# A change to a kernel

A Trainium2 kernel in Tile. Each change is traced through the code before it is run; then its result is given, and at the end why.

## The inputs

From the reference program:

~~~python
kernel_name = 'mk_adj_ffn_d1_adj_256_b60fc5'
~~~

The reference program's inputs, by name, type and shape:

~~~text
x: float32 [4096, 256]
adj: float32 [4096, 4096]
L0_gnn_neigh_W: float32 [256, 256]
L0_gnn_lin_W: float32 [256, 512]
L0_ffn_ln1_w: float32 [256]
L0_ffn_ln2_w: float32 [256]
L0_ffn_wq: float32 [256, 256]
L0_ffn_wk: float32 [128, 256]
L0_ffn_wv: float32 [128, 256]
L0_ffn_wo: float32 [256, 256]
L0_ffn_router_w: float32 [8, 256]
L0_ffn_w1: float32 [8, 682, 256]
L0_ffn_w2: float32 [8, 256, 682]
L0_ffn_w3: float32 [8, 682, 256]
~~~

## The kernel

This version passes the check below. Parts that the changes do not touch are left out, as marked.

~~~python
from contextlib import ExitStack
import concourse.bass as bass
import concourse.tile as tile
from concourse import mybir
from concourse.masks import make_identity, make_causal_mask
from concourse._compat import with_exitstack
F32 = mybir.dt.float32
I32 = mybir.dt.int32
SP = mybir.EngineType.SP
AF = mybir.ActivationFunctionType
ALU = mybir.AluOpType
AX = mybir.AxisListType
PSUM = bass.MemoryType.PSUM
P = 128
N = 4096
C = 256
NB = 8
TB = 4
NH, NKV, HD = 4, 2, 64
HEAD_ORDER = (0, 2, 1, 3)
NE = 8
HID = 682
NF = 5
TAIL = HID - NF * P
T0 = 64
ORDER = (3, 0, 4, 1, 5, 2, 6, 7)
# ... lines 27 to 30 left out
GR = 256
SM = 128
NA = -((NE * (GR - 1) - 2 * (N - 512)) // GR)
NW = -((NE * (GR - 1) - 2 * N) // GR)
# ... lines 35 to 37 left out
TURNS = list(range(ALONE)) + [
    g for _, g in sorted(
        ((g - first + 0.5) / (end - first), g)
        for first, end in ((ALONE, NW - LAST), (NW, NG)) for g in range(first, end)
    )
] + list(range(NW - LAST, NW))
PADS = 512 + SM
REG = N + SM
ROW = C + 1 + NE
@with_exitstack
def fast_kernel(
    ctx: ExitStack,
    tc: tile.TileContext,
    x: bass.AP,
    adj: bass.AP,
    neigh_w: bass.AP,
    lin_t: bass.AP,
    wqkv: bass.AP,
    wo_t: bass.AP,
    router_t: bass.AP,
    ln1: bass.AP,
    ln2: bass.AP,
    w13: bass.AP,
    w2: bass.AP,
    cos: bass.AP,
    sin: bass.AP,
    out: bass.AP,
    flag: bass.AP,
):
    nc = tc.nc
    ctx.enter_context(tc.manual_schedule())
    const = ctx.enter_context(tc.tile_pool(name="const", bufs=1))
# ... lines 70 to 73 left out
    nc.gpsimd.affine_select(
        out=tri, in_=tri, pattern=[[1, P]], compare_op=ALU.is_gt, fill=0.0,
        base=0, channel_multiplier=-1,
    )
    ones = const.tile([P, P], F32, name="ones")
    nc.gpsimd.memset(ones, 1.0)
    run = [const.tile([P, NE], F32, name=f"run{b}") for b in range(NB + 1)]
# ... lines 81 to 87 stand in the diff
    half = const.tile([P, TB, 1], F32, name="half")
    nc.gpsimd.memset(half, -0.5)
    experts = const.tile([P, TB, NE], F32, name="experts")
    for e in range(NE):
        nc.gpsimd.memset(experts[:, :, e : e + 1], float(e))
    wo_sb = const.tile([P, 2, C], F32, name="wo_sb")
# ... lines 94 to 121 left out
    def power(dst, src, scale, eps):
        nc.gpsimd.tensor_scalar(dst, src, scale, eps, op0=ALU.mult, op1=ALU.add)
# ... lines 124 to 130 left out
    kvp = kv_scope.enter_context(tc.tile_pool(name="kv", bufs=1))
    kT = [kvp.tile([P, 512], F32, name=f"kT{b}") for b in range(NB)]
    vv = [kvp.tile([P, TB, NKV * HD], F32, name=f"vv{b}") for b in range(NB)]
    def rotated(pool, b, t, hT, pj, ro, r2, cs, sn):
# ... lines 135 to 151 left out
        sq = r2.rearrange("p h s d -> p h (s d)")
# ... lines 153 to 164 left out
    with (
        tc.tile_pool(name="gw", bufs=1) as gw,
        tc.tile_pool(name="adjs", bufs=4) as adjs,
        tc.tile_pool(name="gx", bufs=2) as gx,
        tc.tile_pool(name="g_acc", bufs=4, space=PSUM) as p_acc,
        tc.tile_pool(name="g_tr", bufs=2, space=PSUM) as p_tr,
        tc.tile_pool(name="g_pj", bufs=2, space=PSUM) as p_pj,
    ):
# ... lines 173 to 221 left out
                tr = p_tr.tile([P, 2, 2, P], F32, tag="tr", name="tr")
# ... lines 223 to 236 left out
        inputs, turned = {}, {}
        def normed_x(b):
            stats(gx, b)
            power(rstd[b], mv[b][:, :, 1:2], 1.0, EPS_LN)
            inputs[b] = gx.tile([P, TB, C], F32, tag="f", name=f"f_{b}")
# ... lines 242 to 244 left out
        def turned_x(b):
            turned[b] = gx.tile([P, 2, 512], F32, tag="fT", name=f"fT_{b}")
# ... lines 247 to 282 left out
        def qkv(b):
            made = {}
            def norm():
# ... lines 286 to 292 left out
            def turn():
                made["hT"] = gx.tile([P, 2, 512], F32, tag="fT", name=f"hT_{b}")
                transposed(made["h0"], made["hT"], ln1_sb)
            def rotate(t):
                pj = p_pj.tile([P, 512], F32, tag="pj", name=f"pq_{b}_{t}")
                ro, r2 = (
                    gx.tile([P, 6, 2, HD // 2], F32, tag=tag, name=f"{tag}_{b}_{t}")
                    for tag in ("ro", "r2")
                )
                i = b * TB + t
                rotated(
                    gx, b, t, made["hT"], pj, ro, r2, cos_sb[:, i, None, :], sin_sb[:, i, None, :]
                )
                made[t] = ro
            def turn_heads(t):
                tr = p_tr.tile([P, 2, 2, P], F32, tag="tr", name=f"trq_{b}_{t}")
                heads(b, t, made.pop(t), tr)
            return {
                0: [norm], 1: [turn], 2: [lambda: rotate(0)], 3: [lambda: rotate(1)],
                4: [lambda: turn_heads(0), lambda: rotate(2)],
                5: [lambda: turn_heads(1), lambda: rotate(3)],
                6: [lambda: turn_heads(2), lambda: turn_heads(3)],
# ... lines 315 to 325 left out
        steps = {
# ... lines 327 to 332 left out
        steps[3].append(load_rest)
        aggregate(0, steps)
        for b in range(1, NB):
            aggregate(b, qkv(b - 1))
# ... lines 337 to 347 stand in the diff
        puts = []
        def scores(b, p, s):
            sb, i = divmod(s, TB)
            off = i * P if sb == b else 0
            w = 512 - off
            ps = p_sc.tile([P, 2, 512], F32, tag="sc", name=f"sc_{b}_{p}_{s}")
            for j in range(2):
                hd = slice(j * HD, (j + 1) * HD)
                nc.tensor.matmul(
                    ps[:, j, :w], kT[sb][hd, i * P : (i + 1) * P], qT[b][hd, p, off:],
                    start=True, stop=True,
                )
            pt = sp.tile([P, 2, 512], F32, tag="pt", name=f"pt_{b}_{p}_{s}")
            nc.scalar.activation(pt[:, :, :w], ps[:, :, :w], AF.Exp, scale=HD ** -0.5)
            if sb == b:
                nc.gpsimd.affine_select(
                    out=pt[:, :, 0:P], in_=pt[:, :, 0:P], pattern=[[0, 2], [1, P]],
# ... lines 365 to 389 stand in the diff
            for j in range(2):
                nc.tensor.matmul(
                    den[j * HD : (j + 1) * HD, :], ones[:, 0:HD], total[:, j, :],
                    start=True, stop=True,
# ... lines 394 to 422 stand in the diff
            if b == ORDER[-1]:
                free(put, "first sums", "the tokens of the first groups are others")
# ... lines 425 to 431 stand in the diff
                        tr[:, c, t, :], x2[:, 2 * h + t, c * P : (c + 1) * P], ident
                    )
            for c in range(2):
# ... lines 435 to 437 left out
                    AF.Copy, scale=ln2_sb[:, c : c + 1],
                )
# ... lines 440 to 446 stand in the diff
        def over(v):
            return v.to_broadcast([P, TB, NE])
# ... lines 449 to 455 stand in the diff
                        ps[32 * t : 32 * (t + 1), :], router_sb[:, c, :],
                        qT[b][:, c, t * P : (t + 1) * P],
# ... lines 458 to 469 stand in the diff
            top = small("r_top", b, 1)
            nc.vector.tensor_reduce(top, pr, AX.X, ALU.max)
# ... lines 472 to 474 left out
        def choose(b):
            pr = picks[b][1]
            tot = small("r_tot", b, 1)
            nc.vector.tensor_reduce(tot, pr, AX.X, ALU.add)
            nc.vector.reciprocal(tot, tot)
            nc.vector.tensor_mul(pr, pr, over(tot))
            def best(tag, but=None):
                m = small(f"r_m{tag}", b, 1)
                nc.vector.tensor_reduce(m, pr, AX.X, ALU.max)
                cand = small("r_cand", b)
                nc.vector.tensor_tensor(cand, pr, over(m), op=ALU.is_lt)
                nc.vector.scalar_tensor_tensor(
                    cand, cand, float(2 * NE), experts, op0=ALU.mult, op1=ALU.add
                )
                if but is not None:
                    nc.vector.scalar_tensor_tensor(
                        cand, but, float(4 * NE), cand, op0=ALU.mult, op1=ALU.add
                    )
                i = small("r_i", b, 1)
                nc.vector.tensor_reduce(i, cand, AX.X, ALU.min)
                oh = small(f"r_oh{tag}", b)
                nc.vector.tensor_tensor(oh, experts, over(i), op=ALU.is_equal)
                return m, oh
            m1, oh1 = best("1")
            nc.vector.scalar_tensor_tensor(pr, oh1, -4.0, pr, op0=ALU.mult, op1=ALU.add)
            m2, oh2 = best("2", oh1)
            den = small("r_den", b, 1)
            nc.vector.scalar_tensor_tensor(den, m1, 1e-9, m2, op0=ALU.add, op1=ALU.add)
            nc.vector.reciprocal(den, den)
            took = small("r_took", b)
            nc.vector.tensor_add(took, oh1, oh2)
            chosen[b] = oh1, oh2, m1, m2, den, took
        def place(b):
# ... lines 508 to 520 stand in the diff
            for t in range(TB):
                to = run[k + 1] if t == TB - 1 else place[:, t + 1, :]
                nc.vector.tensor_add(to, place[:, t, :], counts[:, 1, t, :])
            nc.vector.tensor_add(place, place, counts[:, 0])
            slots = ax.tile([P, 2, TB, 1], I32, tag="r_slots", name=f"slots_{b}")
            for i, oh in ((0, oh1), (1, oh2)):
                at = small("r_at", b)
                nc.vector.tensor_mul(at, oh, place)
                sl = small(f"r_sl{i}", b, 1)
                nc.vector.tensor_reduce(sl, at, AX.X, ALU.add)
# ... lines 531 to 534 left out
            nc.vector.tensor_mul(row[:, :, C + 1 : ROW], oh1, over(den))
            chosen[b] = slots
        def scaled(b, t):
            row = flats[b]
            x2 = row[:, t, 0:C]
            nc.gpsimd.tensor_scalar(x2, x2, picks[b][0][:, t], None, op0=ALU.mult)
            nc.gpsimd.iota(
                row[:, t, C : C + 1].bitcast(I32), pattern=[[0, 1]],
                base=b * 512 + t * P, channel_multiplier=1,
            )
# ... lines 545 to 548 left out
        gap = ax.tile([P, 1], F32, name="gap", bufs=1)
        def scatter(b, t, k):
            nc.gpsimd.memset(gap, 0.0)
            put = nc.gpsimd.indirect_dma_start(
                out=lists[:, :],
                out_offset=bass.IndirectOffsetOnAxis(ap=chosen[b][:, k, t, :], axis=0),
                in_=flats[b][:, t, :], in_offset=None,
            )
            free(put, "rows", "no two rows have the same place")
            join(put, "rows")
            if b == ORDER[-1]:
                free(put, "first reads", "the rows of the first groups are others")
# ... lines 561 to 583 stand in the diff
            def scales():
                stats(ax, b)
                var = mv[b][:, :, 1:2]
                power(rstd[b], var, 1.0, EPS_LN)
                power(both[b], var, *BOTH)
            def norm():
                made["h0"] = ax.tile([P, TB, ROW], F32, tag="row", name="h0_l")
                for t in range(TB):
# ... lines 592 to 598 stand in the diff
                            tr[:, c, t, :], made["h0"][:, 2 * h + t, c * P : (c + 1) * P], ident
                        )
                for c in range(2):
                    nc.scalar.activation(
                        made["hT"][:, c, h * 2 * P : (h + 1) * 2 * P],
                        tr[:, c].rearrange("p t i -> p (t i)"),
                        AF.Copy, scale=ln1_sb[:, c : c + 1],
# ... lines 606 to 640 stand in the diff
                qk2 = ax.tile([1, 2, 2], F32, tag="qk2", name="qk2", bufs=1)
                nc.vector.tensor_mul(
                    qk2, top[:, 0:4].rearrange("o (p j) -> o p j", j=2),
                    top[:, None, 4:6].to_broadcast([1, 2, 2]),
                )
                most = ax.tile([1, 1], F32, tag="most", name="most", bufs=1)
                nc.vector.tensor_reduce(most, qk2.rearrange("o p j -> o (p j)"), AX.X, ALU.max)
                nc.vector.tensor_scalar(most, most, 64.0 * LIMIT * LIMIT, None, op0=ALU.is_le)
# ... lines 649 to 663 stand in the diff
                t, pattern=[[step, n]], base=first, channel_multiplier=0,
                allow_small_or_imprecise_dtypes=True,
            )
            return t
        limits = {size: step_iota(f"limits{size}", N // size, 0, size) for size in (GR, SM)}
        groups = step_iota("groups", NG - NW, 0, 1)
        starts = {size: step_iota(f"starts{size}", NG - NW, 0, size) for size in (GR, SM)}
        base = eg.tile([P, NE + 1], F32, name="base")
        nc.gpsimd.iota(
            base, pattern=[[REG, NE + 1]], base=0, channel_multiplier=0,
            allow_small_or_imprecise_dtypes=True,
        )
        table = eg.tile([P, 2, NG], I32, name="table")
        pads_at = eg.tile([P, NE], I32, name="pads_at")
        mine = eg.tile([P, NG, NE], F32, name="mine")
        def make_table(b, whole, g0, n):
            size = GR if whole else SM
            most = N // size
            k = f"{g0}"
            left = eg.tile([P, NE], F32, tag="left", name="left" + k)
            nc.vector.tensor_sub(left, run[b], base[:, 0:NE])
            if whole:
                nc.vector.tensor_scalar(left, left, float(1 - size), None, op0=ALU.add)
            more = eg.tile([P, NE, most], F32, tag="more", name="more" + k)
            nc.vector.tensor_tensor(
                more, left[:, :, None].to_broadcast([P, NE, most]),
                limits[size][:, None, :].to_broadcast([P, NE, most]), op=ALU.is_gt,
            )
            ng = eg.tile([P, NE, 1], F32, tag="ng", name="ng" + k)
            nc.vector.tensor_reduce(ng, more, AX.X, ALU.add)
            ngf = ng.rearrange("p e o -> p (e o)")
            ends = eg.tile([P, NE], F32, tag="ends", name="ends" + k)
            nc.vector.tensor_tensor_scan(
                ends, ones[:, 0:NE], ngf, 0.0, op0=ALU.mult, op1=ALU.add
            )
            past = eg.tile([P, n, NE], F32, tag="past", name="past" + k)
            nc.vector.tensor_tensor(
                past, ends[:, None, :].to_broadcast([P, n, NE]),
                groups[:, 0:n, None].to_broadcast([P, n, NE]), op=ALU.is_le,
            )
            skip = eg.tile([P, NE], F32, tag="skip", name="skip" + k)
            nc.vector.tensor_sub(skip, base[:, 1 : NE + 1], base[:, 0:NE])
            nc.vector.scalar_tensor_tensor(
                skip, ngf, float(-size), skip, op0=ALU.mult, op1=ALU.add
            )
            which = eg.tile([P, n, 1], F32, tag="which", name="which" + k)
            nc.vector.tensor_reduce(which, past, AX.X, ALU.add)
            skips = eg.tile([P, n, NE], F32, tag="skips", name="skips" + k)
            nc.vector.tensor_mul(skips, past, skip[:, None, :].to_broadcast([P, n, NE]))
            first = eg.tile([P, n, 1], F32, tag="first", name="first" + k)
            nc.vector.tensor_reduce(first, skips, AX.X, ALU.add)
            ff = first.rearrange("p g o -> p (g o)")
            nc.vector.scalar_tensor_tensor(
                ff, ff, base[:, 0:1], starts[size][:, 0:n], op0=ALU.add, op1=ALU.add
            )
            nc.vector.tensor_scalar_min(ff, ff, float(NE * REG))
# ... lines 720 to 726 left out
            nc.vector.tensor_scalar(
                own[:, :, 0:1], past[:, :, 0:1], -1.0, 1.0, op0=ALU.mult, op1=ALU.add
            )
            if whole:
                nc.vector.tensor_scalar_min(ends, ends, float(n))
                nc.vector.tensor_sub(left[:, 1:NE], ends[:, 1:NE], ends[:, 0 : NE - 1])
                nc.vector.tensor_copy(left[:, 0:1], ends[:, 0:1])
                nc.vector.scalar_tensor_tensor(
                    base[:, 0:NE], left, float(size), base[:, 0:NE], op0=ALU.mult, op1=ALU.add
                )
        def entry(t, most):
            return nc.values_load(
                t, engines=[SP], min_val=0, max_val=most,
                skip_runtime_bounds_check_because="the lists are as long as the tokens are many",
            )
        def write_pads(b):
            nc.vector.tensor_copy(pads_at, run[b])
# ... lines 744 to 750 stand in the diff
        tails = [eg.tile([P, GR], F32, name=f"tail{n}") for n in range(2)]
        for t in tails:
            nc.gpsimd.memset(t, 0.0)
        at13 = (qT_all[:, 0 : 2 * W13], qT_all[:, 2 * W13 : 4 * W13], res_all[:, 0 : 2 * W13])
        W2 = (NF + 1) * C
# ... lines 756 to 761 left out
        w2s = [a.rearrange("p (k c) -> p k c", k=NF + 1) for a in at2]
        rows, hidden_of, inputs_of, expert_of = {}, {}, {}, {}
        def halves(i):
            return HALF if i < NW else 1
        def load13(k):
            i = TURNS[k]
            expert_of[i] = entry(table[0:1, 1, i : i + 1], NE - 1)
            nc.sync.dma_start(
                w13s[k % 3], w13[bass.ds(expert_of[i], 1)].rearrange("o p c w -> p (o c) w")
            )
        def load2(k):
            i = TURNS[k]
            nc.sync.dma_start(
                w2s[k % 3],
                w2[bass.ds(expert_of.pop(i), 1)].rearrange("o p k c -> p (o k) c"),
            )
        def load_rows(k):
            i = TURNS[k]
            n = halves(i)
            at = entry(table[0:1, 0, i : i + 1], NE * REG - (GR if i < NW else 0))
            r = ex.tile([P, HALF, ROW], F32, tag="rows", name=f"rows_{i}", bufs=5)
            get = nc.sync.dma_start(
                r[:, 0:n, :], lists[bass.ds(at, n * P), :].rearrange("(h p) c -> p h c", p=P)
            )
            if i < NA:
                free(get, "late writes", "the rows of the first groups are whole by then")
                join(get, "first reads")
            rows[i] = r
# ... lines 790 to 796 stand in the diff
                        tr[:, c, h, :], rows[i][:, h, c * P : (c + 1) * P], ident
                    )
            xT = ex.tile([P, 2, n * P], F32, tag="xT", name=f"xT_{i}")
# ... lines 800 to 805 left out
        def hidden(k, step=None):
            i = TURNS[k]
            n = halves(i) * P
            w13_sb, xT = w13s[k % 3], inputs_of.pop(i)
            hT = ex.tile([P, NF, n], F32, tag="hT", name=f"hT_{i}")
            for q in range(0, NF + 1, 2):
                ps = p_sc.tile([P, 2, 2, GR], F32, tag="sc", name=f"h_{i}_{q}")[:, :, :, 0:n]
                for m in range(2 * q, min(2 * q + 4, 2 * NF + 1)):
                    for c in range(2):
                        nc.tensor.matmul(
                            ps[:, m % 2, m // 2 - q, :], w13_sb[:, c, m * P : (m + 1) * P],
                            xT[:, c, :], start=(c == 0), stop=(c == 1),
                        )
                both = 2 if q + 1 < NF else 1
                si = ax.tile([P, 2, n], F32, tag="rden", name=f"si_{i}_{q}")
                nc.scalar.activation(si[:, 0:both, :], ps[:, 0, 0:both, :], AF.Silu)
                nc.vector.tensor_mul(
                    hT[:, q : q + both, :], si[:, 0:both, :], ps[:, 1, 0:both, :]
                )
                if step and q < NF - 1:
                    step()
            nc.scalar.activation(si[T0 : T0 + TAIL, 1, :], ps[0:TAIL, 0, 1, :], AF.Silu)
            tail = tails[k % 2][:, 0:n]
            nc.vector.tensor_mul(
                tail[T0 : T0 + TAIL, :], si[T0 : T0 + TAIL, 1, :], ps[T0 : T0 + TAIL, 0, 1, :]
            )
            hidden_of[i] = (hT, tail)
        def combine(k):
# ... lines 834 to 836 left out
            hT, tail = hidden_of.pop(i)
            r = rows.pop(i)
            pick = ex.tile([P, n, NE], F32, tag="pick", name=f"pick_{i}")
            nc.vector.tensor_mul(
                pick, r[:, 0:n, C + 1 : ROW], mine[:, i : i + 1, :].to_broadcast([P, n, NE])
# ... lines 842 to 852 stand in the diff
                for q in range(NF + 1):
                    nc.tensor.matmul(
                        ps[h if last else 0][:, h, :],
                        hT[:, q, cols] if q < NF else tail[:, cols],
                        w2_sb[:, q, :], start=(q == 0), stop=(q == NF),
                    )
            for h in range(0 if last else n):
                products(h)
            for h in range(n):
                if last:
                    products(h)
                nc.vector.tensor_scalar(
                    y[:, h, :], ps[h if last else 0][:, h, :], gt[:, h], None, op0=ALU.mult
                )
                nc.gpsimd.memset(gap, 0.0)
                put = nc.gpsimd.indirect_dma_start(
                    out=(acc_dram if k < NG - LAST else out)[:, :],
                    out_offset=bass.IndirectOffsetOnAxis(
                        ap=r[:, h, C : C + 1].bitcast(I32), axis=0
                    ),
                    in_=y[:, h, :], in_offset=None, compute_op=ALU.add,
# ... lines 874 to 878 left out
                if i < NA:
                    free(put, "last x", "the tokens of the first groups are others")
                    join(put, "first sums")
        def begin_experts():
            make_table(NB - 1, True, 0, NA)
            write_pads(NB - 1)
            for i in range(4):
                load_rows(i)
# ... lines 887 to 921 stand in the diff
        prepare(0)
        for k in range(NG):
            if k + 2 < NG:
# ... lines 925 to 932 left out
            if k == NG - LAST:
                nc.sync.dma_start(out, acc_dram[0:N, :])
# ... lines 935 to 941 left out
def general_kernel(
    ctx: ExitStack,
    tc: tile.TileContext,
    x: bass.AP,
    adj: bass.AP,
    neigh_w: bass.AP,
    lin_t: bass.AP,
    wqkv: bass.AP,
    wo_t: bass.AP,
    router_t: bass.AP,
    ln1: bass.AP,
    ln2: bass.AP,
    w13: bass.AP,
    w2: bass.AP,
    cos: bass.AP,
    sin: bass.AP,
    out: bass.AP,
):
    nc = tc.nc
    const = ctx.enter_context(tc.tile_pool(name="z_const", bufs=1))
# ... lines 962 to 972 left out
    wo_sb = const.tile([P, 2, C], F32, name="z_wo_sb")
# ... lines 974 to 995 left out
    def rms_scale(pool, src, b):
        ss = pool.tile([P, TB], F32, tag="ss", name=f"z_ss_{b}")
        for t in range(TB):
            sq = pool.tile([P, C], F32, tag="sq", name=f"z_sq_{b}_{t}")
# ... lines 1000 to 1006 left out
    kvp = kv_scope.enter_context(tc.tile_pool(name="z_kv", bufs=1))
    kT = [kvp.tile([P, 512], F32, name=f"z_kT{b}") for b in range(NB)]
    vv = [kvp.tile([P, TB, NKV * HD], F32, name=f"z_vv{b}") for b in range(NB)]
    with (
        tc.tile_pool(name="z_gw", bufs=1) as gw,
        tc.tile_pool(name="z_adjs", bufs=4) as adjs,
        tc.tile_pool(name="z_gx", bufs=2) as gx,
        tc.tile_pool(name="z_g_acc", bufs=4, space=PSUM) as p_acc,
        tc.tile_pool(name="z_g_tr", bufs=2, space=PSUM) as p_tr,
        tc.tile_pool(name="z_g_pj", bufs=2, space=PSUM) as p_pj,
    ):
# ... lines 1018 to 1050 left out
                tr = p_tr.tile([P, 2, 2, P], F32, tag="tr", name="z_tr")
# ... lines 1052 to 1102 left out
        def qkv(b):
# ... lines 1104 to 1112 left out
            hT = gx.tile([P, 2, 512], F32, tag="fT", name=f"z_hT_{b}")
# ... lines 1114 to 1138 left out
                tr = p_tr.tile([P, 2, 2, P], F32, tag="tr", name=f"z_trq_{b}_{t}")
# ... lines 1140 to 1152 left out
    with (
        tc.tile_pool(name="z_sp", bufs=4) as sp,
        tc.tile_pool(name="z_ax", bufs=2) as ax,
        tc.tile_pool(name="z_a_sc", bufs=3, space=PSUM) as p_sc,
        tc.tile_pool(name="z_a_tr", bufs=2, space=PSUM) as p_tr,
        tc.tile_pool(name="z_a_av", bufs=2, space=PSUM) as p_av,
        tc.tile_pool(name="z_a_ms", bufs=1, space=PSUM) as p_ms,
    ):
        probs, dens, avs, ys, flats = {}, {}, {}, {}, {}
        n_copies = [0]
        def scores(t, p):
            b, tt = divmod(t, TB)
            if p == 0:
                dens[t] = ax.tile([P, NH], F32, tag="den", name=f"z_den_{t}", bufs=3)
            s_sb = [sp.tile([P, N], F32, tag="s", name=f"z_s_{t}_{p}_{j}") for j in range(2)]
            mx = [ax.tile([P, NB + 2], F32, tag=f"mx{j}", name=f"z_mx_{t}_{p}_{j}") for j in range(2)]
            n = 0
            for sb in range(b + 1):
                w = 512 if sb < b else (tt + 1) * P
                pss = []
                for j in range(2):
                    ps = p_sc.tile([P, 512], F32, tag="sc", name=f"z_sc_{t}_{p}_{j}_{sb}")
                    hd = slice(j * HD, (j + 1) * HD)
                    nc.tensor.matmul(
                        ps[:, :w], qT[b][hd, p, tt * P : (tt + 1) * P], kT[sb][hd, :w],
                        start=True, stop=True,
                    )
                    pss.append(ps)
                whole = w if sb < b else w - P
                for j in range(2):
                    if whole:
                        nc.vector.tensor_scalar(
                            s_sb[j][:, sb * 512 : sb * 512 + whole], pss[j][:, :whole],
                            HD ** -0.5, None, op0=ALU.mult, op1=ALU.max,
                            accum_out=mx[j][:, n : n + 1],
                        )
                    if sb == b:
                        diag = s_sb[j][:, t * P : (t + 1) * P]
                        nc.vector.scalar_tensor_tensor(
                            diag, pss[j][:, whole:w], HD ** -0.5, mask,
                            op0=ALU.mult, op1=ALU.add,
                        )
                        m = n + bool(whole)
                        nc.vector.tensor_reduce(mx[j][:, m : m + 1], diag, AX.X, ALU.max)
                n += bool(whole)
            for j in range(2):
                neg = ax.tile([P, 1], F32, tag=f"neg{j}", name=f"z_neg_{t}_{p}_{j}")
                nc.vector.tensor_reduce(neg, mx[j][:, : n + 1], AX.X, ALU.max, negate=True)
                h = p + 2 * j
                nc.scalar.activation(
                    s_sb[j][:, : (t + 1) * P], s_sb[j][:, : (t + 1) * P], AF.Exp,
                    bias=neg, accum_out=dens[t][:, h : h + 1],
                )
            probs[t, p] = s_sb
        def values(t, p):
# ... lines 1208 to 1213 left out
            def transposes(u):
                j, sb = u
                k = TB if sb < b else tt + 1
                tr = p_tr.tile([P, TB, P], F32, tag="tr", name=f"z_trp_{t}_{p}_{j}_{sb}")
# ... lines 1218 to 1220 left out
                pt = ax.tile([P, TB, P], F32, tag="pt", name=f"z_pt_{t}_{p}_{j}_{sb}", bufs=3)
# ... lines 1222 to 1227 left out
            def products(u):
                j, sb = u
                pt = pts.pop(u)
# ... lines 1231 to 1242 left out
            if p == 1:
                if tt == 0:
                    ys[b] = ax.tile([P, TB, NH, HD], F32, tag="y", name=f"z_y_{b}", bufs=1)
                rden = ax.tile([P, NH, 1], F32, tag="rden", name=f"z_rden_{t}")
# ... lines 1247 to 1250 left out
        def project(b):
            y = ys.pop(b).rearrange("p t h d -> p t (h d)")
            x2 = ax.tile([P, TB, C], F32, tag="x2", name=f"z_x2_{b}", bufs=1)
            for t in range(TB):
                layernorm(x2[:, t, :], b, t)
            for h in range(2):
                tr = p_tr.tile([P, 2, 2, P], F32, tag="tr", name=f"z_try_{b}_{h}")
                for t in range(2):
                    for c in range(2):
                        nc.tensor.transpose(
                            tr[:, t, c, :], y[:, 2 * h + t, c * P : (c + 1) * P], ident
                        )
                yT = ax.tile([P, 2, 2, P], F32, tag="pt", name=f"z_yT_{b}_{h}", bufs=3)
                nc.scalar.copy(yT, tr)
                ps = p_ms.tile([P, 2, C], F32, tag="ms", name=f"z_po_{b}_{h}")
                for t in range(2):
                    for c in range(2):
                        nc.tensor.matmul(
                            ps[:, t, :], yT[:, t, c, :], wo_sb[:, c, :],
                            start=(c == 0), stop=(c == 1),
                        )
                nc.vector.tensor_add(
                    x2[:, 2 * h : 2 * h + 2, :], x2[:, 2 * h : 2 * h + 2, :], ps
                )
            nc.gpsimd.tensor_add(res[b], res[b], x2)
            ri = rms_scale(ax, x2, b)
            for t in range(TB):
                nc.gpsimd.tensor_scalar(
                    x2[:, t, :], x2[:, t, :], ri[:, t : t + 1], None, op0=ALU.mult
                )
            flats[b] = x2
        def route(b):
            x2 = flats.pop(b)
            flatT = qT[b]
            for h in range(2):
                tr = p_tr.tile([P, 2, 2, P], F32, tag="tr", name=f"z_trf_{b}_{h}")
# ... lines 1287 to 1297 left out
            lg = p_ms.tile([P, TB, NE], F32, tag="ms", name=f"z_lg_{b}")
# ... lines 1299 to 1304 left out
            def small(tag, n=NE):
                return ax.tile([P, TB, n], F32, tag=tag, name=f"z_{tag}_{b}", bufs=1)
# ... lines 1307 to 1341 left out
        later = {}
# ... lines 1343 to 1356 left out
    with (
        tc.tile_pool(name="z_ew", bufs=2) as ew,
        tc.tile_pool(name="z_ex", bufs=2) as ex,
        tc.tile_pool(name="z_e_h", bufs=6, space=PSUM) as p_h,
        tc.tile_pool(name="z_e_y", bufs=2, space=PSUM) as p_y,
    ):
# ... lines 1363 to 1369 left out
        def hidden(e, b):
            w13_sb = weights[e][0]
            hT = ex.tile([P, NF + 1, 512], F32, tag="hT", name=f"z_hT_{e}_{b}")
            def product(m):
                ps = p_h.tile([P, 512], F32, tag="h", name=f"z_h_{e}_{b}_{m}")
# ... lines 1375 to 1393 left out
        def combine(e, b, hT):
            w2_sb = weights[e][1]
            for h in range(2):
                ps = p_y.tile([P, 2, C], F32, tag="y", name=f"z_ye_{e}_{b}_{h}")
# ... lines 1398 to 1414 left out
        before = None
        for e in range(NE):
            for b in range(NB):
                if b == 1 and e + 1 < NE:
                    load(e + 1)
                hT = hidden(e, b)
                if before is not None:
                    combine(*before)
                before = (e, b, hT)
# ... lines 1424 to 1438 left out
def _layout(i):
# ... lines 1440 to 1449 left out
    last = 2 * NF * P
# ... lines 1451 to 1494 left out
~~~

## The check

Each version is built for the chip and then run in the instruction-level simulator with its race detector on. The run must end, and the outputs must be finite and agree with the reference within bounds. A version can fail by a data race, a semaphore race, a deadlock, NaN or inf, wrong values, a read of memory that it has not written, or a refusal by the build. The simulator fills memory that was never written with NaN and refuses most reads of bytes that still belong to an earlier tile. Tile gives a tile its slot at its first write; tiles of one tag take their slots in the order in which the code first writes them, while other ready work may be reordered; a deadlock over slots is found when the kernel is built. The race detector takes semaphore waits and drains, with what follows from them, as order. Queue order serves between TensorE's matmuls and transposes, except in the row-tile case below; on another engine it does not order a compute instruction's write after an earlier compute instruction's read, whatever the distance. It also counts as data races, when nothing orders them, two engines on one PSUM bank and 32-partition quadrant, reads included; two matmuls from different row tiles of one tiling mode into one bank and quadrant; and two Pool instructions in which different Q7 cores both read or both write the same 16 partitions, the cores being counted from each operand's start partition. A wait on an engine's compute instruction covers its earlier compute instructions. Most reads of SBUF or PSUM bytes last written under another tensor's name are refused, padding included.

## Change 1, to the kernel above

~~~diff
--- before.py
+++ after.py
@@ -81,7 +81,7 @@
     for e in range(NE):
         nc.gpsimd.memset(run[0][:, e : e + 1], float(e * REG))
     lists = tc.dram_tile([NE * REG + SM, ROW], F32, name="lists")
-    acc_dram = tc.dram_tile([N + PADS, C], F32, name="acc_dram")
+    acc_dram = tc.dram_tile([N + SM, C], F32, name="acc_dram")
     acc_blocks = acc_dram[0:N, :].rearrange("(b t p) c -> b p t c", t=TB, p=P)
     norms = const.tile([P, 6], F32, name="norms")
     nc.gpsimd.memset(norms, 0.0)
@@ -337,11 +337,10 @@
     with (
         tc.tile_pool(name="eg", bufs=1) as eg,
         tc.tile_pool(name="ex", bufs=2) as ex,
-        tc.tile_pool(name="sp", bufs=6) as sp,
+        tc.tile_pool(name="sp", bufs=9) as sp,
         tc.tile_pool(name="ax", bufs=2) as ax,
-        tc.tile_pool(name="a_sc", bufs=2, space=PSUM) as p_sc,
-        tc.tile_pool(name="a_y", bufs=2, space=PSUM) as p_y,
-        tc.tile_pool(name="a_tr", bufs=1, space=PSUM) as p_tr,
+        tc.tile_pool(name="a_sc", bufs=3, space=PSUM) as p_sc,
+        tc.tile_pool(name="a_y", bufs=1, space=PSUM) as p_y,
         tc.tile_pool(name="a_ms", bufs=1, space=PSUM) as p_ms,
     ):
         probs, sums, accs, ys, flats, chosen, squares, picks = ({} for _ in range(8))
@@ -365,25 +364,33 @@
                     compare_op=ALU.is_ge, fill=0.0, base=0, channel_multiplier=-1,
                 )
             probs[b, p, s] = pt
+        def totals(b, p, s):
+            off = max(s - TB * b, 0) * P
+            pt = probs[b, p, s]
+            if s == 0:
+                sums[b, p] = ax.tile([P, 2, 512], F32, tag="sum", name=f"sum_{b}_{p}")
+                if b == 0:
+                    nc.vector.tensor_copy(sums[b, p], pt)
+                return
+            before = probs[b, p, 0] if s == 1 and b else sums[b, p]
+            nc.vector.tensor_add(
+                sums[b, p][:, :, off:], before[:, :, off:], pt[:, :, : 512 - off]
+            )
         def values(b, p, s):
             sb, i = divmod(s, TB)
             off = i * P if sb == b else 0
-            w = 512 - off
             pt = probs.pop((b, p, s))
             if s == 0:
                 accs[b, p] = p_y.tile([P, 512], F32, tag="y", name=f"ya_{b}_{p}")
-                sums[b, p] = ax.tile([P, 2, 512], F32, tag="sum", name=f"sum_{b}_{p}")
-                nc.vector.tensor_copy(sums[b, p], pt)
-            else:
-                nc.vector.tensor_add(
-                    sums[b, p][:, :, off:], sums[b, p][:, :, off:], pt[:, :, :w]
-                )
             for j in range(2):
                 hd = slice(j * HD, (j + 1) * HD)
                 nc.tensor.matmul(
-                    accs[b, p][hd, off:], vv[sb][:, i, hd], pt[:, j, :w],
+                    accs[b, p][hd, off:], vv[sb][:, i, hd], pt[:, j, : 512 - off],
                     start=(s == 0), stop=(s == TB * b + TB - 1),
                 )
+        def unload(b, p):
+            ys[b, p] = ax.tile([P, 512], F32, tag=f"yT{p}", name=f"yT_{b}_{p}")
+            nc.scalar.copy(ys[b, p], accs.pop((b, p)))
         def normalize(b, p):
             den = p_ms.tile([P, 512], F32, tag="ms", name=f"dn_{b}_{p}")
             total = sums.pop((b, p))
@@ -394,29 +401,22 @@
                 )
             rden = ax.tile([P, 512], F32, tag="rden", name=f"rden_{b}_{p}")
             nc.vector.reciprocal(rden, den)
-            yT = ax.tile([P, 512], F32, tag=f"yT{p}", name=f"yT_{b}_{p}")
-            nc.vector.tensor_mul(yT, accs.pop((b, p)), rden)
-            ys[b, p] = yT
+            nc.vector.tensor_mul(ys[b, p], ys[b, p], rden)
         def inputs(b):
             row = ax.tile([P, TB, ROW], F32, tag="row", name=f"row_{b}")
             for t in range(TB):
                 normed(row[:, t, 0:C], b, t, rstd[b][:, t])
             flats[b] = row
-        def project(b):
-            yT = [ys.pop((b, p)) for p in range(2)]
-            x2 = flats[b][:, :, 0:C]
-            for h, pool, tag in ((0, p_ms, "ms"), (1, p_tr, "tr")):
-                ps = pool.tile([P, 2, C], F32, tag=tag, name=f"po_{b}_{h}")
-                for t in range(2):
-                    for c in range(2):
-                        nc.tensor.matmul(
-                            ps[:, t, :], yT[c][:, (2 * h + t) * P : (2 * h + t + 1) * P],
-                            wo_sb[:, c, :],
-                            start=(c == 0), stop=(c == 1),
-                        )
-                nc.vector.tensor_add(
-                    x2[:, 2 * h : 2 * h + 2, :], x2[:, 2 * h : 2 * h + 2, :], ps
-                )
+        def project(b, h):
+            x2 = flats[b][:, 2 * h : 2 * h + 2, 0:C]
+            ps = p_ms.tile([P, 2, C], F32, tag="ms", name=f"po_{b}_{h}")
+            for t in range(2):
+                for c in range(2):
+                    nc.tensor.matmul(
+                        ps[:, t, :], ys[b, c][:, (2 * h + t) * P : (2 * h + t + 1) * P],
+                        wo_sb[:, c, :], start=(c == 0), stop=(c == 1),
+                    )
+            nc.vector.tensor_add(x2, x2, ps)
         def residual(b):
             nc.gpsimd.tensor_add(res[b], res[b], flats[b][:, :, 0:C])
             put = nc.sync.dma_start(acc_blocks[b], res[b])
@@ -425,7 +425,7 @@
                 join(put, "last x")
         def turn(b, h):
             x2 = flats[b][:, :, 0:C]
-            tr = p_tr.tile([P, 2, 2, P], F32, tag="tr", name=f"trf_{b}_{h}")
+            tr = p_ms.tile([P, 2, 2, P], F32, tag="ms", name=f"trf_{b}_{h}")
             for t in range(2):
                 for c in range(2):
                     nc.tensor.transpose(
@@ -440,7 +440,7 @@
             if h == 0:
                 squares[b] = ax.tile([P, TB, 1], F32, tag="ss", name=f"ss_{b}")
             for t in range(2 * h, 2 * h + 2):
-                sq = ax.tile([P, C], F32, tag="sq", name=f"sq_{b}_{t}")
+                sq = ax.tile([P, C], F32, tag="sq", name=f"sq_{b}_{t}", bufs=1)
                 nc.scalar.activation(sq, x2[:, t, :], AF.Square, accum_out=squares[b][:, t])
         def small(tag, b, n=NE):
             return ax.tile([P, TB, n], F32, tag=tag, name=f"{tag}_{b}")
@@ -449,7 +449,7 @@
         def logits(b):
             ri = small("ri", b, 1)
             power(ri, squares.pop(b), 1.0 / C, EPS_RMS)
-            ps = p_tr.tile([P, P], F32, tag="tr", name=f"lgT_{b}")
+            ps = p_ms.tile([P, P], F32, tag="ms", name=f"lgT_{b}")
             for c in range(2):
                 for t in range(TB):
                     nc.tensor.matmul(
@@ -458,12 +458,12 @@
                         start=(c == 0), stop=(c == 1), skip_group_check=True,
                         tile_position=(0, 32 * t),
                     )
-            lgT = ax.tile([P, P], F32, tag="lgT", name=f"lgs_{b}")
+            lgT = ax.tile([P, P], F32, tag="lgT", name=f"lgs_{b}", bufs=1)
             nc.scalar.copy(lgT, ps)
             picks[b] = ri, lgT
         def weigh(b):
             ri, lgT = picks[b]
-            lg = p_tr.tile([P, TB, 32], F32, tag="tr", name=f"lg_{b}")
+            lg = p_ms.tile([P, TB, 32], F32, tag="ms", name=f"lg_{b}")
             nc.tensor.transpose(lg.rearrange("p t e -> p (t e)"), lgT, ident)
             pr = small("r_p", b)
             nc.vector.tensor_mul(pr, lg[:, :, 0:NE], over(ri))
@@ -508,13 +508,13 @@
             row = flats[b]
             oh1, oh2, m1, m2, den, took = chosen.pop(b)
             k = ORDER.index(b)
-            pl = p_tr.tile([P, 2, TB, NE], F32, tag="tr", name=f"pl_{b}")
+            pl = p_ms.tile([P, 2, TB, NE], F32, tag="ms", name=f"pl_{b}")
             for i, w in ((0, tri), (1, ones)):
                 nc.tensor.matmul(
                     pl[:, i].rearrange("p t e -> p (t e)"), w,
                     took.rearrange("p t e -> p (t e)"), start=True, stop=True,
                 )
-            counts = ax.tile([P, 2, TB, NE], F32, tag="r_counts", name=f"counts_{b}")
+            counts = ax.tile([P, 2, TB, NE], F32, tag="r_counts", name=f"counts_{b}", bufs=1)
             nc.vector.tensor_copy(counts, pl)
             place = small("r_place", b)
             nc.vector.tensor_copy(place[:, 0, :], run[k])
@@ -561,23 +561,24 @@
                 join(put, "late writes")
         def after(b):
             return [
-                [lambda: inputs(b)],
+                [None, lambda: inputs(b)],
                 [lambda: normalize(b, 1)],
-                [],
-                [],
-                [lambda: project(b)],
+                [None],
+                [None],
+                [lambda: project(b, 0)],
+                [lambda: project(b, 1)],
                 [lambda: turn(b, 0)],
                 [lambda: turn(b, 1), lambda: residual(b)],
                 [lambda: logits(b)],
                 [lambda: weigh(b)],
-                [lambda: choose(b), lambda: scaled(b, 0)],
-                [lambda: scaled(b, 1)],
+                [None, lambda: choose(b), lambda: scaled(b, 0)],
+                [None, lambda: scaled(b, 1)],
                 [lambda: place(b), lambda: scaled(b, 2)],
-                [lambda: scaled(b, 3), lambda: scatter(b, 0, 0)],
-                [lambda: scatter(b, 0, 1), lambda: scatter(b, 1, 0)],
-                [lambda: scatter(b, 1, 1), lambda: scatter(b, 2, 0)],
-                [lambda: scatter(b, 2, 1), lambda: scatter(b, 3, 0)],
-                [lambda: scatter(b, 3, 1)],
+                [None, lambda: scaled(b, 3), lambda: scatter(b, 0, 0)],
+                [None, lambda: scatter(b, 0, 1), lambda: scatter(b, 1, 0)],
+                [None, lambda: scatter(b, 1, 1), lambda: scatter(b, 2, 0)],
+                [None, lambda: scatter(b, 2, 1), lambda: scatter(b, 3, 0)],
+                [None, lambda: scatter(b, 3, 1)],
             ]
         def last_qkv():
             b, made = NB - 1, {}
@@ -592,7 +593,7 @@
                     normed(made["h0"][:, t, 0:C], b, t, both[b][:, t])
                 made["hT"] = qT[b]
             def turned(h):
-                tr = p_tr.tile([P, 2, 2, P], F32, tag="tr", name=f"tr_l{h}")
+                tr = p_ms.tile([P, 2, 2, P], F32, tag="ms", name=f"tr_l{h}")
                 for t in range(2):
                     for c in range(2):
                         nc.tensor.transpose(
@@ -606,35 +607,35 @@
                     )
             def rotate(t):
                 pj = p_ms.tile([P, 512], F32, tag="ms", name=f"pq_l{t}")
+                room = ex.tile([P, NF, GR], F32, tag="hT", name=f"ro_l{t}")
                 ro, r2 = (
-                    ax.tile([P, 512], F32, tag=tag, name=f"{tag}_l{t}")[:, 0:384].rearrange(
+                    room.rearrange("p k i -> p (k i)")[:, k : k + 384].rearrange(
                         "p (h s d) -> p h s d", s=2, d=HD // 2
                     )
-                    for tag in ("yT0", "yT1")
+                    for k in (0, 384)
                 )
                 rotated(ax, b, t, made["hT"], pj, ro, r2, cos_l[:, t, None, :], sin_l[:, t, None, :])
                 made[t] = ro
             def turn_heads(t):
-                tr = p_tr.tile([P, 2, 2, P], F32, tag="tr", name=f"trq_l{t}")
+                tr = p_ms.tile([P, 2, 2, P], F32, tag="ms", name=f"trq_l{t}")
                 heads(b, t, made.pop(t), tr)
             return [
-                [scales], [norm], [lambda: turned(0)], [lambda: turned(1)],
-                [lambda: rotate(0)],
-                [lambda: turn_heads(0), lambda: rotate(1)],
-                [lambda: turn_heads(1), lambda: rotate(2)],
-                [lambda: turn_heads(2), lambda: rotate(3)],
-                [lambda: turn_heads(3)],
+                [None, scales], [None, norm], [lambda: turned(0)], [lambda: turned(1)],
+                [lambda: rotate(0)], [lambda: rotate(1)],
+                [lambda: turn_heads(0)], [lambda: rotate(2)],
+                [lambda: turn_heads(1)], [lambda: rotate(3)],
+                [lambda: turn_heads(2)], [lambda: turn_heads(3)],
                 *guard(),
             ]
         def guard():
             six = {}
             def first():
-                tn = p_tr.tile([P, 2, 2, P], F32, tag="tr", name="tn")
+                tn = p_ms.tile([P, 2, 2, P], F32, tag="ms", name="tn")
                 nc.tensor.transpose(tn[0:6, 0, 0, :], norms, ident)
                 six["top"] = ax.tile([6, 1], F32, tag="top", name="top", bufs=1)
                 nc.vector.tensor_reduce(six["top"], tn[0:6, 0, 0, :], AX.X, ALU.max)
             def second():
-                tn = p_tr.tile([P, 2, 2, P], F32, tag="tr", name="tn2")
+                tn = p_ms.tile([P, 2, 2, P], F32, tag="ms", name="tn2")
                 nc.tensor.transpose(tn[0:1, 0, 0, 0:6], six["top"], ident[0:6, 0:6])
                 top = ax.tile([1, 6], F32, tag="six", name="six", bufs=1)
                 nc.vector.tensor_copy(top, tn[0:1, 0, 0, 0:6])
@@ -649,15 +650,12 @@
                 nc.vector.tensor_copy(flag, most)
             return [first], [second]
         HALF = GR // P
-        pad = eg.tile([P, PADS // P, ROW], F32, name="pad")
+        pad = eg.tile([P, ROW], F32, name="pad")
         nc.gpsimd.memset(pad, 0.0)
         nc.gpsimd.iota(
-            pad[:, :, C : C + 1].bitcast(I32), pattern=[[1, PADS // P], [0, 1]], base=N,
-            channel_multiplier=PADS // P,
+            pad[:, C : C + 1].bitcast(I32), pattern=[[0, 1]], base=N, channel_multiplier=1
         )
-        nc.sync.dma_start(
-            lists[NE * REG :, :].rearrange("(p k) c -> p k c", p=P), pad[:, 0:1, :]
-        )
+        nc.sync.dma_start(lists[NE * REG :, :], pad)
         def step_iota(name, n, first, step):
             t = eg.tile([P, n], F32, name=name)
             nc.gpsimd.iota(
@@ -744,7 +742,8 @@
             for e in range(NE):
                 at = entry(pads_at[0:1, e : e + 1], e * REG + N - 512)
                 put = nc.sync.dma_start(
-                    lists[bass.ds(at, PADS), :].rearrange("(p k) c -> p k c", p=P), pad
+                    lists[bass.ds(at, PADS), :].rearrange("(k p) c -> p k c", p=P),
+                    pad[:, None, :].to_broadcast([P, PADS // P, ROW]),
                 )
                 free(put, "first reads", "the rows of the first groups come before the list's end")
                 join(put, "late writes")
@@ -790,7 +789,7 @@
         def prepare(k):
             i = TURNS[k]
             n = halves(i)
-            tr = p_tr.tile([P, 2, n, P], F32, tag="tr", name=f"tx_{i}")
+            tr = p_ms.tile([P, 2, n, P], F32, tag="ms", name=f"tx_{i}")
             for h in range(n):
                 for c in range(2):
                     nc.tensor.transpose(
@@ -842,11 +841,11 @@
             )
             gt = ex.tile([P, n, 1], F32, tag="gt", name=f"gt_{i}")
             nc.vector.tensor_reduce(gt, pick, AX.X, ALU.add)
-            y = ex.tile([P, HALF, C], F32, tag="y", name=f"y_{i}")
+            y = ax.tile([P, HALF, C], F32, tag="yT1", name=f"y_{i}")
             last = k == NG - 1
             ps = [
-                p_y.tile([P, HALF, C], F32, tag="y", name=f"ye_{i}_{h}")
-                for h in range(n if last else 1)
+                pool.tile([P, HALF, C], F32, tag=tag, name=f"ye_{i}_{tag}")
+                for pool, tag in ((p_y, "y"), (p_ms, "ms"))[: n if last else 1]
             ]
             def products(h):
                 cols = slice(h * P, (h + 1) * P)
@@ -887,35 +886,49 @@
             for i in range(2):
                 load13(i)
                 load2(i)
-        pairs = [
-            (b, p, s) for b in ORDER for p in range(2) for s in range(0, TB * b + TB, 2)
-        ]
-        later = {}
+        runs = [(b, p, s) for b in ORDER for p in range(2) for s in range(0, TB * b + TB, TB)]
+        later, taken = {}, set()
         def at(n, steps):
-            for k, fs in enumerate(steps):
-                later.setdefault(n + k, []).extend(fs)
-        at(0, last_qkv())
-        for i in range(2):
-            scores(pairs[0][0], 0, i)
-        for n, (b, p, s) in enumerate(pairs):
-            if n + 1 < len(pairs):
-                for i in range(2):
-                    scores(*pairs[n + 1][:2], pairs[n + 1][2] + i)
-            for i in range(2):
-                values(b, p, s + i)
-            if s + 2 == TB * b + TB:
-                if p == 0:
-                    at(n + 1, [[lambda b=b: normalize(b, 0)]])
-                elif b != ORDER[-1]:
-                    at(n, after(b))
-                    if b == ORDER[-2]:
-                        at(n + len(after(b)), [[begin_experts]])
+            for fs in steps:
+                if fs[0] is None:
+                    fs = fs[1:]
+                else:
+                    while n in taken:
+                        n += 1
+                    taken.add(n)
+                later.setdefault(n, []).extend(fs)
+                n += 1
+            return n
+        def place_for_steps(n):
             for f in later.pop(n, []):
                 f()
+        at(0, last_qkv())
+        for i in range(TB):
+            scores(*runs[0][:2], i)
+        for n, (b, p, s) in enumerate(runs):
+            for i in range(TB):
+                totals(b, p, s + i)
+            if n + 1 < len(runs):
+                for i in range(TB):
+                    scores(*runs[n + 1][:2], runs[n + 1][2] + i)
+            place_for_steps(2 * n)
+            for i in range(TB):
+                values(b, p, s + i)
+            if s == TB * b:
+                unload(b, p)
+                if p == 0:
+                    at(2 * n + 2, [[lambda b=b: normalize(b, 0)]])
+                elif b != ORDER[-1]:
+                    end = at(2 * n + 1, after(b))
+                    if b == ORDER[-2]:
+                        at(end, [[None, begin_experts]])
+            place_for_steps(2 * n + 1)
+        for n in sorted(later):
+            place_for_steps(n)
         rest = after(ORDER[-1]) + [
             [lambda: make_table(NB, True, NA, NW - NA)], [lambda: make_table(NB, False, NW, NG - NW)],
         ]
-        rest = iter([fs for fs in rest if fs])
+        rest = iter([fs for fs in ([f for f in fs if f] for fs in rest) if fs])
         def step():
             for f in next(rest, []):
                 f()
~~~

### Trace

1. Hunks in order.
 - `acc_dram` shrinks from 4096+640 to 4096+128 rows.
 - Pools: `sp` 6→9; PSUM becomes `a_sc` 3, `a_y` 1, `a_ms` 1, and `a_tr` goes.
 - `totals` is split from `values`; tag `sum` (two slots, from `ax` `bufs=2`) is now first written there.
 - `unload` copies the accumulator to `yT{p}`; `normalize` multiplies that copy in place.
 - `project` is split by half; all former `tr` tiles take tag `ms`.
 - `sq`, `lgT` and `r_counts` go to one slot.
 - `after` and `last_qkv` gain `None` steps; `ro`/`r2` move into an `ex` `hT` tile.
 - `pad` becomes [P, ROW], broadcast in `write_pads`.
 - `prepare` uses `ms`; `combine` takes `y` from `yT1` and its PSUM from `p_y`/`p_ms`.
 - The attention loop runs in runs of four, with `later`, `taken` and half-step numbers.

2. PSUM space. `sc` is [P,2,512] fp32, 4 KiB or two banks, so three take six; `y` and `ms` take one each. 6+1+1 = 8 banks, all that exist.

3. SBUF space. `sp` adds 3×4096 = 12288 bytes per partition. `pad` gives back 4224 with its slot rounded up to 32 bytes, `ex` tag `y` 4096, and the single-slot tags 1024+512+256. Net growth is 2176 bytes; the total cannot be formed from the printed lines.

4. Can the shorter `acc_dram` repeat an index or overrun? `pad` holds token N+p, so the largest is 4223, inside 4224 rows. `write_pads` uses "(k p) c -> p k c", giving row `at`+j token N + j%128. Any 128 consecutive rows of one pad area then name distinct tokens, and each scatter covers one half of 128 rows. Repeating the source in the middle dim is allowed: the Trainium skill's DMA page says a source may repeat where a destination may not. Rows written: at most e·REG+3584+640 = (e+1)·REG. Lines 874 to 878 are left out; nothing is concluded from them.

5. `totals`, values. For b=0, s=0 copies the whole 512 columns. For b>0, s=0 writes nothing, and s=1 adds `probs[b, p, 0]` to `pt`; its offset is max(1-4b,0)=0, so all of `sums` is defined. `probs[b,p,0]` still exists, since `values` pops it later in the same iteration. At s=4b+i the offset is i·128 on both sides. Values are right.

6. `pt` slots. At the peak, four tiles of the present run and four of the next are live: 8 of 9.

7. `room`: 1280 columns, views 0..383 and 384..767. The order rotate 0, rotate 1, heads 0, rotate 2, heads 1, rotate 3 keeps two live in two slots. In `combine`, the last turn has n=2, so `ps` has one `y` and one `ms` tile, matching `ps[h]`.

8. Half-steps. Runs per b are 2(b+1): b3 is n 0–7, b0 8–9, b4 10–19, b1 20–23, b5 24–35, b2 36–41, b6 42–55, b7 56–71. `at` moves a step past any taken number; a `None` step neither checks nor claims one. `last_qkv` claims 2..13.

9. First trips of tag `sum`. Run 3 ends (3,0) and asks for 8; 8..13 are taken, so `normalize(3,0)` lands at 14, in n=7. `sums[3,1]` is written at n=4 and `sums[0,0]` at the start of n=8, after 14. `after(3)` from 15 puts `normalize(3,1)` at 16 and claims 19..24 and 27. (0,0) asks for 18, which is free. `sums[0,1]` is written at n=9, after 16. `after(0)` from 19 moves `normalize(0,1)` to 25, then claims 28..33 and 36. `sums[4,0]` is written at n=10, after 18; `sums[4,1]` at n=15, after 25. `normalize(4,0)` asks for 30 and gets 34. At most two sums are live so far.

10. Middle trip. Run 19 ends b=4: `at(39, after(4))` gives inputs 39, `normalize(4,1)` 40, two empty steps 41 and 42, project 43 and 44, turn 45 and 46, logits 47, weigh 48, choose 49 (a `None` step), scaled 50, place 51. Claimed: 40, 43..48, 51.
 - Run 21 ends (1,0): `at(44, ...)` finds 44..48 taken, and `normalize(1,0)` lands at 49, the end of n=24.
 - `sums[1,1]` is written in n=22. Run 23 ends (1,1): `after(1)` from 47 asks for 48 and gets 50, so `normalize(1,1)` is in n=25.
 - n=24 opens with `totals(5, 0, ...)`, before half-steps 48 and 49. Its s=1 `nc.vector.tensor_add(sums[b, p]...` is the first write of `sums[5, 0]`.
 At that write both `sum` slots hold `sums[1,0]` and `sums[1,1]`, whose only final readers come later.

11. Could the later readers simply run ahead? `normalize(1,0)` needs a `ms` slot for `dn_1_0`. There is one, and `lg_4` from `weigh(4)` at 48 has it first. `lg_4` is freed by `nc.vector.tensor_mul(pr, lg[:, :, 0:NE], over(ri))`, behind the blocked `tensor_add` in VectorE's code order. In that order the cycle closes: the add waits for the release of `sums[1,0]`; that waits for the `dn_1_0` matmuls; those wait for `ms`; that waits for a VectorE instruction behind the add. The kernel opens `tc.manual_schedule()`, which suggests code order is kept. If VectorE work may overtake the blocked add, the multiply could free `lg_4` and the cycle would open. That is the remaining doubt.

12. Remaining tags. `row`: `flats[3]` 15–32, `flats[0]` 19–41, `flats[4]` from 39, `flats[1]` from 47 to 66; two at most. `yT0`: `ys[4,0]` ends at 44, `ys[1,0]` at 54, and `ys[5,0]` is written at the end of n=29. `normalize(2,0)` asks for 78 and gets 81, before `sums[6,0]` at n=42. Only n=24 overflows. `accs` is copied out by `unload` before the next run's first `values`, so one `y` slot suffices.

13. Weighing. Index ranges, PSUM size, values and the new operands hold. The fault is a third `sum` tile written while two are held, because `taken` pushes `normalize(1,0)` to half-step 49. It does not depend on timing in code order and would be met at build. The forecast is a deadlock over slots, with some chance that reordering dissolves it.

Verdict before the run: it deadlocks (chance of passing: 21 in 100).

### Result

The version deadlocked.

~~~text
DeadlockException: Deadlock detected!
Tile sum_5_0_4192 (needed by I-4193, InstTensorTensor from kernel.py::376) is waiting for a slot of tag 'sum' of pool 'ax' (bufs=2); all of that tag's slots are held by sum_1_0_3976, sum_1_1_4071.
Tile dn_1_0_4264 (needed by I-4265, InstMatmult from kernel.py::398) is waiting for a slot of tag 'ms' of pool 'a_ms' (bufs=1); all of that tag's slots are held by lg_4_4216.
If the tiles on a line above must be live at the same time, raise bufs= for their tag or give some of them another tag.
  line 1504, in kernel: with _tile.TileContext(nc) as tc:
~~~

## Trying a fix

Step 10 found it: sum_5_0_4192 waits at the `totals` add (line 376) while sum_1_0_3976 and sum_1_1_4071 hold `sum`; dn_1_0_4264 waits behind lg_4_4216 for `ms`. The `taken` loop delayed normalize(1,0) from half-step 44 to 49; it must keep 44.

~~~diff
--- before.py
+++ after.py
@@ -918,5 +918,5 @@
                 unload(b, p)
                 if p == 0:
-                    at(2 * n + 2, [[lambda b=b: normalize(b, 0)]])
+                    at(2 * n + 2, [[None, lambda b=b: normalize(b, 0)]])
                 elif b != ORDER[-1]:
                     end = at(2 * n + 1, after(b))
~~~

As a `None` step, normalize(1,0) runs at 44, and normalize(1,1) moves to 49. sums[5,0] then finds only sums[1,1] held. Recounting every run leaves at most two sums live at each write. Half-step 44 now has two users of `ms`, but each printed user empties its tile before the next begins. No space is added. The changed code after attention, hidden by the deadlock so far, remains the main risk. Chance of passing: 76 in 100.

The patched version passed the check.

The pass confirms that no deadlock over slots is left, and the build took the changed code after attention; the patched version was not run on a chip. The patch cures the fault with no added order. It gives up the even spacing: at half-steps 8, 30, 44, 60 and 78 `normalize(b, 0)` now shares with another user of `ms`. A third `sum` slot is another place to mend, at 4096 bytes per partition; it was not tried, and the printed lines do not show whether the space is there. So "it must keep 44" is too strict: it is enough for the slot that `normalize(1,0)` comes before the first write of `sums[5,0]` at the start of n=24, or that a third slot exists.

## Why change 1 failed

A tile waits at its first write until a slot of its tag is released; the rule comes from the check. Before the change, `normalize(b, 0)` was placed at a fixed distance, `at(n + 1, ...)`, and no claim could push it on. The first write of a sum also stood in `values`, after the next scores, and `dn` did not share its slot with the tiles of tag `tr`.

On a chip. The build stops while the instructions are being ordered, so no program exists and nothing reaches a chip.

The trace in hindsight. Steps 10 and 11 decided it, and both lines of the message bear them out. Recounting the failing version gives 14, 16, 18, 25, 34, 40, 49 and 50 for the `normalize` steps up to b=1, and 81 for `normalize(2,0)`, as written. The result goes against the doubt of step 11: `lg_4` still held its slot, so VectorE's later multiply most likely did not overtake the blocked add. Until then that step leaned on what `tc.manual_schedule()` "suggests", a guess about the builder. Step 3 could not form the SBUF total, and nothing was concluded from lines 874 to 878; the patched version leaves those parts unchanged and passed. No second fault showed.

To carry over. When steps are deferred to the next free place in an interleaved loop, work out where each tile's last reader lands and compare it with the first write that needs its slot, counting slots per tag. Then check whether that reader, or anything it waits for, stands behind the waiting write on the same engine; the release of another tag's slot, as here, is one such case.
